# Two fused graph-attention layers with residual layernorm: hand-synchronised five-engine pipeline over 32 row tiles

A Trainium2 kernel in raw Bass, reviewed for correctness before it was run.

## The reference

~~~python
import numpy as np
import jax
import jax.numpy as jnp
def _softmax(x, axis=-1):
    return jax.nn.softmax(x, axis=axis)
def _gelu(x):
    return jax.nn.gelu(x, approximate=True)
def _silu(x):
    return jax.nn.silu(x)
def _sigmoid(x):
    return jax.nn.sigmoid(x)
def _layernorm(x, axis=-1, eps=1e-05):
    m = jnp.mean(x, axis=axis, keepdims=True)
    v = jnp.var(x, axis=axis, keepdims=True)
    return (x - m) / jnp.sqrt(v + eps)
def _scatter_add(tgt, idx, src, axis=0):
    return tgt.at[idx].add(src)
def _segment_sum(src, seg, n):
    return jax.ops.segment_sum(src, seg, n)
kernel_name = 'mk_adj_resnorm_d2_adj_r2_6525d8'
def setup_inputs(seed: int=0):
    np.random.seed(seed)
    _w = jnp.asarray
    def _rec_inputs():
        import jax
        import jax.numpy as jnp
        _gk = jax.random.key(seed)
        x = -0.000929 + 1 * jax.random.normal(jax.random.fold_in(_gk, 1), (4096, 128), jnp.float32)
        _w = (1.0 + jnp.arange(4096, dtype=jnp.float32)) ** (-0.5)
        _w = _w / _w.mean()
        _pij = jnp.clip(0.00195312 * _w[:, None] * _w[None, :], 0.0, 1.0)
        _a = jax.random.uniform(jax.random.fold_in(_gk, 2), (4096, 4096)) < _pij
        adj = _a.astype(jnp.int32)
        return (x, adj)
    x, adj = _rec_inputs()
    def _L0_gnn_setup():
        import jax, jax.numpy as jnp
        import numpy as np
        N = 4096
        IN = 128
        OUT = 128
        THR = 0.0001
        ALPHA = 0.2
        NEG = -1000000000.0
        key = jax.random.key(seed)
        k1, k2, k3, k4 = jax.random.split(key, 4)
        inp = jax.random.normal(k1, (N, IN), jnp.float32)
        W = jax.random.normal(k2, (IN, OUT), jnp.float32) * (1.414 * np.sqrt(2.0 / (IN + OUT)))
        a = jax.random.normal(k3, (2 * OUT, 1), jnp.float32) * (1.414 * np.sqrt(2.0 / (2 * OUT + 1)))
        adj = jax.random.randint(k4, (N, N), 0, 2, jnp.int32)
        return {'input': inp, 'W': W, 'a': a, 'adj': adj, 'M': N}
    _L0_gnn_all = _L0_gnn_setup()
    _L0_gnn_in = {k: v for k, v in _L0_gnn_all.items() if k in ('W', 'a')}
    del _L0_gnn_all
    def _L1_gnn_setup():
        import jax, jax.numpy as jnp
        import numpy as np
        NEG_BIG = -9000000000000000.0
        LEAKY_SLOPE = 0.2
        key = jax.random.key(seed)
        k1, k2, k3 = jax.random.split(key, 3)
        N, M, D = (4096, 4096, 128)
        qs = jax.random.normal(k1, (N, D), dtype=jnp.float32)
        ks = jax.random.normal(k2, (M, D), dtype=jnp.float32)
        HpGraph_e_k = jax.random.randint(k3, (N, M), 0, 2, dtype=jnp.int32)
        return {'qs': qs, 'ks': ks, 'HpGraph_e_k': HpGraph_e_k}
    _L1_gnn_all = _L1_gnn_setup()
    _L1_gnn_in = {k: v for k, v in _L1_gnn_all.items() if k in ('ks',)}
    del _L1_gnn_all
    return {'x': x, 'adj': adj, 'L0_gnn_W': _L0_gnn_in['W'], 'L0_gnn_a': _L0_gnn_in['a'], 'L1_gnn_ks': _L1_gnn_in['ks']}
def reference(x, adj, L0_gnn_W, L0_gnn_a, L1_gnn_ks):
    import jax
    import jax.numpy as jnp
    def _L0_gnn_ref(input, W, a, adj, M):
        import jax, jax.numpy as jnp
        import numpy as np
        N = 4096
        IN = 128
        OUT = 128
        THR = 0.0001
        ALPHA = 0.2
        NEG = -1000000000.0
        h = input @ W
        a_src = a[:OUT, 0]
        a_dst = a[OUT:, 0]
        e = jax.nn.leaky_relu((h[:M] @ a_src)[:, None] + (h @ a_dst)[None, :], negative_slope=ALPHA)
        valid = (adj[:M] > 0) & (h.sum(axis=1) != 0)[None, :]
        att = jax.nn.softmax(jnp.where(valid, e, NEG), axis=1)
        att = jnp.where(valid, att, 0.0)
        L = valid.sum(axis=1).astype(h.dtype)
        top = att.max(axis=1)
        attention = jnp.where(att >= THR, att, 0.0) * L[:, None]
        attention = jnp.where((top > THR)[:, None], attention, 0.0)
        h_prime = attention @ h
        return jax.nn.elu(h[:M] + h_prime)
    def _L1_gnn_ref(qs, ks, HpGraph_e_k):
        import jax, jax.numpy as jnp
        import numpy as np
        NEG_BIG = -9000000000000000.0
        LEAKY_SLOPE = 0.2
        scores = jnp.einsum('nd,md->nm', qs, ks)
        scores = jax.nn.leaky_relu(scores, negative_slope=LEAKY_SLOPE)
        scores = jnp.where(HpGraph_e_k > 0, scores, NEG_BIG)
        attn = jax.nn.softmax(scores, axis=1)
        return jnp.einsum('nm,md->nd', attn, ks)
    x = _layernorm(x + _L0_gnn_ref(x, L0_gnn_W, L0_gnn_a, adj, 4096), axis=-1)
    x = _layernorm(x + _L1_gnn_ref(x, L1_gnn_ks, adj), axis=-1)
    return x
_drawn_inputs = setup_inputs
def setup_inputs(seed=0):
    import zlib
    import numpy as np
    out = dict(_drawn_inputs(seed))
    spreads = {}
    factors = {}
    for name, (base, spread) in spreads.items():
        noise = np.random.default_rng([zlib.crc32(name.encode()), seed]).standard_normal(out[name].shape)
        drawn = base * np.exp(spread * noise) if base else spread * noise
        out[name] = jnp.asarray(drawn.astype(out[name].dtype))
    for name, factor in factors.items():
        out[name] = (out[name] * factor).astype(out[name].dtype)
    return out
~~~

## The kernel

A first version; none has passed the check yet.

The kernel computes both attention layers in one pass. In slot t, layer 0 of row tile t runs beside layer 1 of tile t-1, the final normalisation of tile t-2 and the mask and bias preparation of tile t+1. Score and transpose chunks rotate through three two-bank PSUM slots, and bank 6 and bank 7 hold the two output accumulators. Edges enter as an additive -2^100 mask, leaky ReLU is folded into a max or ReLU plus a scale, and layer-1 scores use split fp16 products for near-fp32 accuracy. In the slots, cross-engine and same-engine dependencies are carried by counting semaphores whose targets are computed from the tile number.

~~~python
from contextlib import ExitStack
import concourse.bass as bass
from concourse import mybir
P = 128
CHUNK = 1024
BANK = 512
SLOTS = 3
SLOPE = 0.2
THR = 1e-4
EPS = 1e-5
NO_EDGE = 2.0 ** 100
ZERO_ROW = 2.0 ** 60
NO_ROW_MAX = 2.0 ** 50
ALU = mybir.AluOpType
ACT = mybir.ActivationFunctionType
AX = mybir.AxisListType
F32 = mybir.dt.float32
F16 = mybir.dt.float16
BF16 = mybir.dt.bfloat16
I32 = mybir.dt.int32
class Tile:
    def __init__(self, pair, off=0):
        self.pair, self.off = pair, off
    def __add__(self, k):
        return Tile(self.pair, self.off + k)
    @property
    def n(self):
        return self.pair * 2 + self.off
    @property
    def par(self):
        return self.off % 2
    @property
    def half(self):
        return self.pair + self.off // 2
    def count(self, per, k=0):
        return self.pair * (2 * per) + (self.off * per + k)
def graph_layers(nc, x, adj, W, a, ks, out):
    N, D = x.shape
    TILES = N // P
    BLOCKS = N // P
    CHUNKS = N // CHUNK
    PER = CHUNK // P
    assert D == P and TILES % 2 == 0 and CHUNKS == 4
    adj_rows = adj.rearrange("(t p) n -> t p n", p=P)
    x_rows = x.rearrange("(t p) d -> t p d", p=P)
    out_rows = out.rearrange("(t p) d -> t p d", p=P)
    with ExitStack() as ctx:
        def sb(name, shape, dt):
            return ctx.enter_context(nc.sbuf_tensor(name, shape, dt))
        def sem(name):
            return ctx.enter_context(nc.semaphore(name))
        def sem2(name):
            return [sem(name + "_even"), sem(name + "_odd")]
        adj_sb = [sb(f"adj_sb{i}", [P, N], I32) for i in range(2)]
        mask = [sb(f"mask{i}", [P, N], BF16) for i in range(2)]
        att0 = [sb(f"att0_{i}", [P, N], F32) for i in range(2)]
        att1 = sb("att1", [P, N], F32)
        att0T = sb("att0T", [P, N], F32)
        att1T = sb("att1T", [P, N], F32)
        d_all = sb("d_all", [P, N], F32)
        h_all = sb("h_all", [P, BLOCKS, D], F32)
        k_all = sb("k_all", [P, BLOCKS, D], F32)
        kT = sb("kT", [P, 2, N], F16)
        x_all = att0[1][:, :].rearrange("p (b d) -> p b d", d=D)
        xT = att1
        hT = att0T
        zero_row = att0[0]
        ident = sb("ident", [P, P], F32)
        ones = sb("ones", [P, P], F32)
        w_sb = sb("w_sb", [P, D], F32)
        a_sb = sb("a_sb", [P, 2], F32)
        a_dst_wide = sb("a_dst_wide", [P, P], F32)
        s_all = sb("s_all", [P, TILES], F32)
        neg_s_all = sb("neg_s_all", [P, TILES], F32)
        ident_b = sb("ident_b", [P, P], BF16)
        any_zero_f = sb("any_zero_f", [P, 1], F32)
        any_zero = sb("any_zero", [P, 1], I32)
        def pair(name, shape, dt=F32):
            return [sb(f"{name}{i}", shape, dt) for i in range(2)]
        top0 = pair("top0", [P, 1])
        neg0 = pair("neg0", [P, 1])
        lneg0 = pair("lneg0", [P, 1])
        bias0 = pair("bias0", [P, 1])
        absent = pair("absent", [P, 1])
        zeroed = pair("zeroed", [P, 1])
        z0 = pair("z0", [P, 1])
        cut0 = pair("cut0", [P, 1])
        z0_safe = pair("z0_safe", [P, 1])
        rz0 = pair("rz0", [P, 1])
        passes = pair("passes", [P, 1])
        edges = pair("edges", [P, 1])
        degree = pair("degree", [P, 1])
        coef0 = pair("coef0", [P, 1])
        top1 = pair("top1", [P, CHUNKS])
        bias1 = pair("bias1", [P, 1])
        z1 = pair("z1", [P, 1])
        rz1 = pair("rz1", [P, 1])
        x_sb = pair("x_sb", [P, D])
        y = pair("y", [P, D])
        y_neg = pair("y_neg", [P, D])
        y_exp = pair("y_exp", [P, D])
        y_pos = pair("y_pos", [P, D])
        y_posx = pair("y_posx", [P, D])
        res0 = pair("res0", [P, D])
        stat0 = pair("stat0", [P, 6])
        mv0 = pair("mv0", [P, 2])
        rstd0 = pair("rstd0", [P, 1])
        x1 = pair("x1", [P, D])
        qT = sb("qT", [P, 2, P], F16)
        res1 = pair("res1", [P, D])
        stat1 = pair("stat1", [P, 6])
        mv1 = pair("mv1", [P, 2])
        rstd1 = pair("rstd1", [P, 1])
        var0 = pair("var0", [P, 1])
        var1 = pair("var1", [P, 1])
        minus_half = sb("minus_half", [P, 1], F32)
        x2 = pair("x2", [P, D])
        work = ctx.enter_context(nc.psum_tensor("work", [P, SLOTS, CHUNK], F32))
        bank6 = ctx.enter_context(nc.psum_tensor("bank6", [P, BANK], F32))
        bank7 = ctx.enter_context(nc.psum_tensor("bank7", [P, BANK], F32))
        acc0 = bank6[:, 0:D]
        qT_ps = bank6[:, D:2 * D]
        s_ps = bank6[:, 2 * D:2 * D + TILES]
        acc1 = bank7[:, 0:D]
        adj_in, x_in, out_sent = sem2("adj_in"), sem2("x_in"), sem2("out_sent")
        small_in, xall_in, kall_in = sem("small_in"), sem("xall_in"), sem("kall_in")
        consts_zeroed, consts_ready, a_wide_ready = sem("consts_zeroed"), sem("consts_ready"), sem("a_wide_ready")
        setup_filled, setup_act, setup_dve = sem("setup_filled"), sem("setup_act"), sem("setup_dve")
        s_filled, s_ready = sem("s_filled"), sem("s_ready")
        zero_found, zero_max, zero_flag = sem("zero_found"), sem("zero_max"), sem("zero_flag")
        neg_s_ready, ident_b_ready = sem("neg_s_ready"), sem("ident_b_ready")
        mask_built, masked0, neg0_ready, lneg0_ready = sem("mask_built"), sem("masked0"), sem("neg0_ready"), sem("lneg0_ready")
        bias0_ready, bent0 = sem("bias0_ready"), sem("bent0")
        exp0 = sem("exp0")
        cut0_ready, z0_safe_ready, rz0_ready, cut_done = sem("cut0_ready"), sem("z0_safe_ready"), sem("rz0_ready"), sem("cut_done")
        passes_ready, edges_ready, degree_ready, coef0_ready = (
            sem("passes_ready"), sem("edges_ready"), sem("degree_ready"), sem("coef0_ready"))
        turned0, copied0, summed0 = sem("turned0"), sem("copied0"), sem("summed0")
        y_ready, y_neg_ready, y_exp_ready, y_pos_ready, y_posx_ready = (
            sem("y_ready"), sem("y_neg_ready"), sem("y_exp_ready"), sem("y_pos_ready"), sem("y_posx_ready"))
        res0_ready, stat0_ready, mv0_ready, rstd0_ready, x1_ready = (
            sem("res0_ready"), sem("stat0_ready"), sem("mv0_ready"), sem("rstd0_ready"), sem("x1_ready"))
        q_turned, q_high, q_low = sem("q_turned"), sem("q_high"), sem("q_low")
        scored, relu1, bent1, bias1_ready, exp1 = sem("scored"), sem("relu1"), sem("bent1"), sem("bias1_ready"), sem("exp1")
        turned1, copied1, summed1 = sem("turned1"), sem("copied1"), sem("summed1")
        rz1_ready, res1_ready, stat1_ready, mv1_ready, rstd1_ready, x2_ready = (
            sem("rz1_ready"), sem("res1_ready"), sem("stat1_ready"), sem("mv1_ready"),
            sem("rstd1_ready"), sem("x2_ready"))
        passed = sem("passed")
        var0_ready, var1_ready, minus_half_ready = sem("var0_ready"), sem("var1_ready"), sem("minus_half_ready")
        block = ctx.enter_context(nc.Block())
        def cols(c):
            return slice(c * CHUNK, (c + 1) * CHUNK)
        X_AT, K_AT, HT_AT, H_AT, D_AT = 0, CHUNKS, 2 * CHUNKS, 3 * CHUNKS, 4 * CHUNKS
        D_CHUNKS = N // BANK
        def wait_emptied(eng, n):
            if n < 0:
                return
            if n >= D_AT:
                eng.wait_ge(setup_dve, CHUNKS + n - D_AT + 1)
            elif K_AT <= n < HT_AT:
                eng.wait_ge(setup_dve, n - K_AT + 1)
            else:
                eng.wait_ge(setup_act, n + 1)
        def wait_apart(eng, semaphore, value):
            eng.wait_ge(semaphore, value)
            eng.sem_inc(passed, 1)
        def run_slots(eng, slot):
            slot(Tile(0, 0), ahead=True, layer0=True, layer1=False, last=False)
            slot(Tile(0, 1), ahead=True, layer0=True, layer1=True, last=False)
            with eng.Fori(1, TILES // 2 - 1) as i:
                slot(Tile(i, 0), ahead=True, layer0=True, layer1=True, last=True)
                slot(Tile(i, 1), ahead=True, layer0=True, layer1=True, last=True)
            end = Tile(TILES // 2 - 1, 0)
            slot(end, ahead=True, layer0=True, layer1=True, last=True)
            slot(end + 1, ahead=False, layer0=True, layer1=True, last=True)
            slot(end + 2, ahead=False, layer0=False, layer1=True, last=True)
            slot(end + 3, ahead=False, layer0=False, layer1=False, last=True)
        @block.sync
        def _(sp):
            sp.dma_start(x_all, x.rearrange("(b p) d -> p b d", p=P)).then_inc(xall_in, 16)
            sp.dma_start(w_sb[:, :], W).then_inc(small_in, 16)
            for i in range(2):
                sp.dma_start(a_sb[:, i:i + 1], a[i * D:(i + 1) * D, :]).then_inc(small_in, 16)
            sp.dma_start(k_all[:, :, :], ks.rearrange("(b p) d -> p b d", p=P)).then_inc(kall_in, 16)
            for t in range(2):
                sp.dma_start(adj_sb[t][:, :], adj_rows[t]).then_inc(adj_in[t], 16)
            sp.dma_start(x_sb[0][:, :], x_rows[0]).then_inc(x_in[0], 16)
            def load_adj(t):
                sp.wait_ge(bias0_ready, t.count(1, -1))
                sp.dma_start(adj_sb[t.par][:, :], adj_rows[t.n]).then_inc(adj_in[t.par], 16)
            def slot(t, ahead, layer0, layer1, last):
                if ahead:
                    if last or layer1:
                        sp.wait_ge(y_posx_ready, t.count(1))
                    sp.dma_start(x_sb[(t + 1).par][:, :], x_rows[(t + 1).n]).then_inc(x_in[(t + 1).par], 16)
                if last:
                    w = t + -2
                    sp.wait_ge(x2_ready, w.count(1, 1))
                    sp.dma_start(out_rows[w.n], x2[w.par][:, :]).then_inc(out_sent[w.par], 16)
            def slot_with_adj(t, **kinds):
                slot(t, **kinds)
                load_adj(t + 3)
            sp_first = [dict(ahead=True, layer0=True, layer1=False, last=False),
                        dict(ahead=True, layer0=True, layer1=True, last=False)]
            steady = dict(ahead=True, layer0=True, layer1=True, last=True)
            load_adj(Tile(0, 2))
            slot_with_adj(Tile(0, 0), **sp_first[0])
            slot_with_adj(Tile(0, 1), **sp_first[1])
            with sp.Fori(1, TILES // 2 - 2) as i:
                slot_with_adj(Tile(i, 0), **steady)
                slot_with_adj(Tile(i, 1), **steady)
            end = Tile(TILES // 2 - 2, 0)
            slot_with_adj(end, **steady)
            slot(end + 1, **steady)
            slot(end + 2, **steady)
            slot(end + 3, ahead=False, layer0=True, layer1=True, last=True)
            slot(end + 4, ahead=False, layer0=False, layer1=True, last=True)
            slot(end + 5, ahead=False, layer0=False, layer1=False, last=True)
            for p in range(2):
                sp.wait_ge(out_sent[p], 16 * (TILES // 2))
        @block.tensor
        def _(pe):
            def turn_x(c):
                wait_emptied(pe, X_AT + c - SLOTS)
                for b in range(PER):
                    mm = pe.transpose(work[:, (X_AT + c) % SLOTS, b * P:(b + 1) * P], x_all[:, c * PER + b, :],
                                      ident[:, :])
                mm.then_inc(setup_filled, 1)
            def turn_k(c):
                wait_emptied(pe, K_AT + c - SLOTS)
                for b in range(PER):
                    mm = pe.transpose(work[:, (K_AT + c) % SLOTS, b * P:(b + 1) * P], k_all[:, c * PER + b, :],
                                      ident[:, :])
                mm.then_inc(setup_filled, 1)
            def make_hT(c):
                pe.wait_ge(setup_act, X_AT + c + 1)
                wait_emptied(pe, HT_AT + c - SLOTS)
                for b in range(CHUNK // BANK):
                    lo = c * CHUNK + b * BANK
                    mm = pe.matmul(work[:, (HT_AT + c) % SLOTS, b * BANK:(b + 1) * BANK], w_sb[:, :],
                                   xT[:, lo:lo + BANK], start=True, stop=True)
                mm.then_inc(setup_filled, 1)
            def make_h(c):
                pe.wait_ge(setup_act, HT_AT + c + 1)
                wait_emptied(pe, H_AT + c - SLOTS)
                for b in range(PER):
                    lo = (c * PER + b) * P
                    mm = pe.transpose(work[:, (H_AT + c) % SLOTS, b * P:(b + 1) * P], hT[:, lo:lo + P], ident[:, :])
                mm.then_inc(setup_filled, 1)
            def make_d(c):
                wait_emptied(pe, D_AT + c - SLOTS)
                rhs = hT[:, c * BANK:(c + 1) * BANK]
                pe.matmul(work[:, (D_AT + c) % SLOTS, 0:BANK], ones[:, :], rhs, start=True, stop=True)
                pe.matmul(work[:, (D_AT + c) % SLOTS, BANK:CHUNK], a_dst_wide[:, :], rhs, start=True,
                          stop=True).then_inc(setup_filled, 1)
            pe.wait_ge(consts_ready, 2)
            pe.wait_ge(xall_in, 16)
            for c in range(CHUNKS):
                turn_x(c)
            pe.wait_ge(kall_in, 16)
            for c in range(CHUNKS):
                turn_k(c)
            pe.wait_ge(small_in, 48)
            for c in range(CHUNKS):
                make_hT(c)
            for c in range(CHUNKS):
                make_h(c)
            for b in range(BLOCKS):
                mm = pe.matmul(s_ps[:, b:b + 1], hT[:, b * P:(b + 1) * P], a_sb[:, 0:1], start=True, stop=True)
            mm.then_inc(s_filled, 1)
            pe.wait_ge(a_wide_ready, 1)
            for c in range(D_CHUNKS):
                make_d(c)
            pe.wait_ge(setup_dve, CHUNKS + D_CHUNKS)
            pe.wait_ge(ident_b_ready, 1)
            def score(u, c, first):
                pe.wait_ge(q_high, u.count(1, 1))
                pe.wait_ge(q_low, u.count(1, 1))
                if c < SLOTS:
                    if not first:
                        pe.wait_ge(copied1, u.count(4, c - 2))
                else:
                    pe.wait_ge(bent1, u.count(4, 1))
                pieces = [(work[:, c % SLOTS, b * BANK:(b + 1) * BANK],
                           slice(c * CHUNK + b * BANK, c * CHUNK + (b + 1) * BANK)) for b in range(CHUNK // BANK)]
                for o, part in pieces:
                    pe.matmul(o, ident_b[:, :], mask[u.par][:, part], start=True, stop=False)
                for o, part in pieces:
                    pe.matmul(o, qT[:, 0, :], kT[:, 0, part], start=False, stop=False)
                    pe.matmul(o, qT[:, 0, :], kT[:, 1, part], start=False, stop=False)
                for o, part in pieces:
                    mm = pe.matmul(o, qT[:, 1, :], kT[:, 0, part], start=False, stop=True)
                mm.then_inc(scored, 1)
            def turn0(t, c, layer1):
                pe.wait_ge(cut_done, t.count(2, 1 + c // 2))
                if c < 3:
                    if layer1:
                        pe.wait_ge(bent1, (t + -1).count(4, c + 2))
                else:
                    pe.wait_ge(copied0, t.count(4, 1))
                for b in range(PER):
                    lo = (c * PER + b) * P
                    mm = pe.transpose(work[:, (4 + c) % SLOTS, b * P:(b + 1) * P], att0[t.par][:, lo:lo + P],
                                      ident[:, :])
                mm.then_inc(turned0, 1)
            def sum0(t, c, layer1):
                pe.wait_ge(copied0, t.count(4, c + 1))
                if c == 0 and layer1:
                    pe.wait_ge(y_ready, t.count(1))
                for b in range(PER):
                    k = c * PER + b
                    mm = pe.matmul(acc0, att0T[:, k * P:(k + 1) * P], h_all[:, k, :], start=(k == 0),
                                   stop=(k == BLOCKS - 1))
                mm.then_inc(summed0, 1)
            def turn1(u, c, layer0):
                pe.wait_ge(exp1, u.count(1, 1))
                if c < 3:
                    if layer0:
                        pe.wait_ge(copied0, (u + 1).count(4, c + 2))
                else:
                    pe.wait_ge(copied1, u.count(4, 1))
                for b in range(PER):
                    lo = (c * PER + b) * P
                    mm = pe.transpose(work[:, (8 + c) % SLOTS, b * P:(b + 1) * P], att1[:, lo:lo + P], ident[:, :])
                mm.then_inc(turned1, 1)
            def sum1(u, c, first):
                pe.wait_ge(copied1, u.count(4, c + 1))
                if c == 0 and not first:
                    pe.wait_ge(res1_ready, u.count(1))
                for b in range(PER):
                    k = c * PER + b
                    mm = pe.matmul(acc1, att1T[:, k * P:(k + 1) * P], k_all[:, k, :], start=(k == 0),
                                   stop=(k == BLOCKS - 1))
                mm.then_inc(summed1, 1)
            def turn_q(t):
                pe.wait_ge(x1_ready, t.count(1, 1))
                pe.transpose(qT_ps, x1[t.par][:, :], ident[:, :]).then_inc(q_turned, 1)
            def slot(t, ahead, layer0, layer1, last):
                u = t + -1
                if layer1:
                    for c in range(CHUNKS):
                        score(u, c, not last)
                if layer0:
                    turn0(t, 0, layer1)
                    turn0(t, 1, layer1)
                    sum0(t, 0, layer1)
                    turn0(t, 2, layer1)
                    sum0(t, 1, layer1)
                    turn0(t, 3, layer1)
                    sum0(t, 2, layer1)
                if layer1:
                    turn1(u, 0, layer0)
                if layer0:
                    sum0(t, 3, layer1)
                if layer1:
                    turn1(u, 1, layer0)
                    sum1(u, 0, not last)
                    turn1(u, 2, layer0)
                    sum1(u, 1, not last)
                    turn1(u, 3, layer0)
                    sum1(u, 2, not last)
                if layer0:
                    turn_q(t)
                if layer1:
                    sum1(u, 3, not last)
            run_slots(pe, slot)
        @block.scalar
        def _(act):
            for c in range(CHUNKS):
                act.wait_ge(setup_filled, X_AT + c + 1)
                nc.scalar.copy(xT[:, cols(c)], work[:, (X_AT + c) % SLOTS, :]).then_inc(setup_act, 1)
            for c in range(CHUNKS):
                act.wait_ge(setup_filled, K_AT + c + 1)
                nc.scalar.copy(kT[:, 0, cols(c)], work[:, (K_AT + c) % SLOTS, :]).then_inc(setup_act, 1)
            for c in range(CHUNKS):
                act.wait_ge(setup_filled, HT_AT + c + 1)
                nc.scalar.copy(hT[:, cols(c)], work[:, (HT_AT + c) % SLOTS, :]).then_inc(setup_act, 1)
            for c in range(CHUNKS):
                act.wait_ge(setup_filled, H_AT + c + 1)
                nc.scalar.copy(h_all[:, c * PER:(c + 1) * PER, :], work[:, (H_AT + c) % SLOTS, :].rearrange(
                    "p (b d) -> p b d", d=D)).then_inc(setup_act, 1)
            def raise0(f):
                act.wait_ge(bent0, f.count(1, 1))
                act.wait_ge(bias0_ready, f.count(1, 1))
                b = att0[f.par]
                nc.scalar.activation(b[:, :], b[:, :], ACT.Exp, bias=bias0[f.par][:, :], scale=1.0 - SLOPE,
                                     accum_out=z0[f.par][:, :]).then_inc(exp0, 1)
            def copy0(t, c, layer1):
                act.wait_ge(turned0, t.count(4, c + 1))
                if layer1:
                    act.wait_ge(summed0, (t + -1).count(4, c + 1))
                nc.scalar.copy(att0T[:, cols(c)], work[:, (4 + c) % SLOTS, :]).then_inc(copied0, 1)
            def relu_part1(u, c):
                act.wait_ge(scored, u.count(4, c + 1))
                if c == 0:
                    act.wait_ge(turned1, u.count(4))
                nc.scalar.activation(att1[:, cols(c)], work[:, c % SLOTS, :], ACT.Relu,
                                     scale=1.0 / SLOPE - 1.0).then_inc(relu1, 1)
            def raise1(u):
                act.wait_ge(bent1, u.count(4, 4))
                act.wait_ge(bias1_ready, u.count(1, 1))
                nc.scalar.activation(att1[:, :], att1[:, :], ACT.Exp, bias=bias1[u.par][:, :],
                                     accum_out=z1[u.par][:, :]).then_inc(exp1, 1)
            def copy1(u, c, first):
                act.wait_ge(turned1, u.count(4, c + 1))
                if not first:
                    act.wait_ge(summed1, (u + -1).count(4, c + 1))
                nc.scalar.copy(att1T[:, cols(c)], work[:, (8 + c) % SLOTS, :]).then_inc(copied1, 1)
            def elu_exp(t):
                act.wait_ge(y_neg_ready, t.count(1, 1))
                nc.scalar.activation(y_exp[t.par][:, :], y_neg[t.par][:, :], ACT.Exp).then_inc(y_exp_ready, 1)
            def q_high_part(t):
                act.wait_ge(q_turned, t.count(1, 1))
                nc.scalar.copy(qT[:, 0, :], qT_ps).then_inc(q_high, 1)
            raise0(Tile(0))
            def slot(t, ahead, layer0, layer1, last):
                u, f = t + -1, t + 1
                if layer1:
                    for c in range(CHUNKS):
                        relu_part1(u, c)
                if layer0:
                    copy0(t, 0, layer1)
                    copy0(t, 1, layer1)
                if layer0:
                    copy0(t, 2, layer1)
                    copy0(t, 3, layer1)
                if layer1:
                    raise1(u)
                    copy1(u, 0, not last)
                if layer0:
                    elu_exp(t)
                if layer1:
                    copy1(u, 1, not last)
                if ahead:
                    raise0(f)
                if layer1:
                    copy1(u, 2, not last)
                    copy1(u, 3, not last)
                if layer0:
                    q_high_part(t)
            run_slots(act, slot)
        @block.vector
        def _(dve):
            dve.wait_ge(small_in, 48)
            dve.wait_ge(consts_ready, 2)
            nc.vector.tensor_scalar(a_dst_wide[:, :], ones[:, :], a_sb[:, 1:2], None, ALU.mult).then_inc(a_wide_ready, 1)
            nc.vector.memset(zeroed[0][:, :], 0.0)
            nc.vector.memset(zeroed[1][:, :], 0.0)
            nc.vector.tensor_copy(ident_b[:, :], ident[:, :]).then_inc(ident_b_ready, 1)
            for c in range(CHUNKS):
                dve.wait_ge(setup_act, K_AT + c + 1)
                nc.vector.tensor_tensor(kT[:, 1, cols(c)], work[:, (K_AT + c) % SLOTS, :], kT[:, 0, cols(c)],
                                        ALU.subtract).then_inc(setup_dve, 1)
            dve.wait_ge(s_filled, 1)
            nc.vector.tensor_copy(s_all[:, :], s_ps).then_inc(s_ready, 1)
            nc.vector.tensor_scalar(neg_s_all[:, :], s_ps, -1.0, None, ALU.mult).then_inc(neg_s_ready, 1)
            for c in range(D_CHUNKS):
                dve.wait_ge(setup_filled, D_AT + c + 1)
                part = slice(c * BANK, (c + 1) * BANK)
                nc.vector.tensor_scalar(zero_row[:, part], work[:, (D_AT + c) % SLOTS, 0:BANK], 0.0, None,
                                        ALU.is_equal).then_inc(zero_found, 1)
                dve.wait_ge(zero_found, c + 1)
                nc.vector.scalar_tensor_tensor(d_all[:, part], zero_row[:, part], -ZERO_ROW,
                                               work[:, (D_AT + c) % SLOTS, BANK:CHUNK], ALU.mult,
                                               ALU.add).then_inc(setup_dve, 1)
            nc.vector.reduce_max(any_zero_f[:, :], zero_row[:, :], AX.X).then_inc(zero_max, 1)
            dve.wait_ge(zero_max, 1)
            nc.vector.tensor_copy(any_zero[:, :], any_zero_f[:, :]).then_inc(zero_flag, 1)
            dve.wait_ge(zero_flag, 1)
            dve.wait_ge(s_ready, 1)
            dve.wait_ge(neg_s_ready, 1)
            has_zero_rows = dve.value_load(any_zero[0:1, 0:1], min_val=0, max_val=1)
            dve.wait_ge(setup_dve, CHUNKS + D_CHUNKS)
            def ahead_of(f, first):
                p = f.par
                dve.wait_ge(adj_in[p], f.half * 16 + 16)
                nc.vector.tensor_scalar(mask[p][:, :], adj_sb[p][:, :], 0.0, -NO_EDGE, ALU.is_le,
                                        ALU.mult).then_inc(mask_built, 1)
                dve.wait_ge(mask_built, f.count(1, 1))
                if not first:
                    wait_apart(dve, turned0, f.count(4, -4))
                nc.vector.tensor_tensor_reduce(att0[p][:, :], mask[p][:, :], d_all[:, :], SLOPE / (1.0 - SLOPE),
                                               -3.0e38, ALU.add, ALU.max, top0[p][:, :]).then_inc(masked0, 1)
                dve.wait_ge(masked0, f.count(1, 1))
                nc.vector.scalar_tensor_tensor(att0[p][:, :], d_all[:, :], neg_s_all[:, bass.ds(f.n, 1)],
                                               att0[p][:, :], ALU.max, ALU.add,
                                               accum_out=absent[p][:, :]).then_inc(bent0, 1)
                nc.vector.tensor_scalar(neg0[p][:, :], top0[p][:, :], -(1.0 - SLOPE) / SLOPE,
                                        s_all[:, bass.ds(f.n, 1)], ALU.mult, ALU.subtract).then_inc(neg0_ready, 1)
                dve.wait_ge(neg0_ready, f.count(1, 1))
                nc.vector.scalar_tensor_tensor(lneg0[p][:, :], neg0[p][:, :], SLOPE, neg0[p][:, :], ALU.mult,
                                               ALU.min).then_inc(lneg0_ready, 1)
                wait_apart(dve, bent0, f.count(1, 1))
                with nc.vector.If(has_zero_rows):
                    nc.vector.tensor_scalar(adj_sb[p][:, :].bitcast(F32), att0[p][:, :],
                                            -ZERO_ROW * SLOPE / (1.0 - SLOPE), 0.0, ALU.is_equal, ALU.add,
                                            accum_out=zeroed[p][:, :])
                dve.wait_ge(lneg0_ready, f.count(1, 1))
                nc.vector.tensor_scalar(bias0[p][:, :], lneg0[p][:, :], NO_ROW_MAX, s_all[:, bass.ds(f.n, 1)],
                                        ALU.min, ALU.add).then_inc(bias0_ready, 1)
            def cut(t):
                p = t.par
                dve.wait_ge(exp0, t.count(1, 1))
                nc.vector.tensor_scalar(cut0[p][:, :], z0[p][:, :], THR, None, ALU.mult).then_inc(cut0_ready, 1)
                nc.vector.tensor_scalar(z0_safe[p][:, :], z0[p][:, :], 1e-30, None, ALU.max).then_inc(z0_safe_ready, 1)
                dve.wait_ge(cut0_ready, t.count(1, 1))
                for half in range(2):
                    part = slice(half * (N // 2), (half + 1) * (N // 2))
                    nc.vector.scalar_tensor_tensor(att0[p][:, part], att0[p][:, part], cut0[p][:, :],
                                                   att0[p][:, part], ALU.is_ge, ALU.mult).then_inc(cut_done, 1)
                dve.wait_ge(z0_safe_ready, t.count(1, 1))
                nc.vector.reciprocal(rz0[p][:, :], z0_safe[p][:, :]).then_inc(rz0_ready, 1)
            def bend1(u, c):
                wait_apart(dve, relu1, u.count(4, c + 1))
                nc.vector.tensor_tensor_reduce(att1[:, cols(c)], work[:, c % SLOTS, :], att1[:, cols(c)], SLOPE,
                                               -3.0e38, ALU.add, ALU.max,
                                               top1[u.par][:, c:c + 1]).then_inc(bent1, 1)
            def maximum1(u):
                dve.wait_ge(bent1, u.count(4, 4))
                nc.vector.tensor_reduce(bias1[u.par][:, :], top1[u.par][:, :], AX.X, ALU.max,
                                        negate=True).then_inc(bias1_ready, 1)
            def residual0(t):
                p = t.par
                dve.wait_ge(summed0, t.count(4, 4))
                dve.wait_ge(coef0_ready, t.count(1, 1))
                nc.vector.scalar_tensor_tensor(y[p][:, :], acc0, coef0[p][:, :], h_all[:, t.n, :], ALU.mult,
                                               ALU.add).then_inc(y_ready, 1)
            def norm0(t):
                p = t.par
                dve.wait_ge(res0_ready, t.count(1, 1))
                nc.vector.bn_stats(stat0[p][:, :], res0[p][:, :]).then_inc(stat0_ready, 1)
                wait_apart(dve, stat0_ready, t.count(1, 1))
                nc.vector.bn_aggr(mv0[p][:, :], stat0[p][:, :]).then_inc(mv0_ready, 1)
            def q_low_part(t):
                dve.wait_ge(q_high, t.count(1, 1))
                nc.vector.tensor_tensor(qT[:, 1, :], qT_ps, qT[:, 0, :], ALU.subtract).then_inc(q_low, 1)
            def finish1(w):
                p = w.par
                dve.wait_ge(exp1, w.count(1, 1))
                nc.vector.reciprocal(rz1[p][:, :], z1[p][:, :]).then_inc(rz1_ready, 1)
                dve.wait_ge(rz1_ready, w.count(1, 1))
                dve.wait_ge(summed1, w.count(4, 4))
                nc.vector.scalar_tensor_tensor(res1[p][:, :], acc1, rz1[p][:, :], x1[p][:, :], ALU.mult,
                                               ALU.add).then_inc(res1_ready, 1)
                dve.wait_ge(res1_ready, w.count(1, 1))
                nc.vector.bn_stats(stat1[p][:, :], res1[p][:, :]).then_inc(stat1_ready, 1)
                wait_apart(dve, stat1_ready, w.count(1, 1))
                nc.vector.bn_aggr(mv1[p][:, :], stat1[p][:, :]).then_inc(mv1_ready, 1)
            ahead_of(Tile(0), True)
            def slot(t, ahead, layer0, layer1, last):
                u, f, w = t + -1, t + 1, t + -2
                if layer0:
                    cut(t)
                if last:
                    finish1(w)
                if layer1:
                    for c in range(CHUNKS):
                        bend1(u, c)
                    maximum1(u)
                if ahead:
                    ahead_of(f, not layer1)
                if layer0:
                    residual0(t)
                    norm0(t)
                if layer0:
                    q_low_part(t)
            run_slots(dve, slot)
        @block.gpsimd
        def _(pool):
            nc.gpsimd.memset(minus_half[:, :], -0.5).then_inc(minus_half_ready, 1)
            nc.gpsimd.memset(ones[:, :], 1.0).then_inc(consts_ready, 1)
            nc.gpsimd.memset(ident[:, :], 0.0).then_inc(consts_zeroed, 1)
            pool.wait_ge(consts_zeroed, 1)
            nc.gpsimd.affine_select(out=ident[:, :], in_=ident[:, :], compare_op=ALU.not_equal, fill=1.0, base=0,
                                    pattern=[[-1, P]], channel_multiplier=1).then_inc(consts_ready, 1)
            def coefficient(t):
                p = t.par
                wait_apart(pool, bias0_ready, t.count(1, 1))
                nc.gpsimd.tensor_scalar(edges[p][:, :], absent[p][:, :], 1.0 / (NO_EDGE * SLOPE / (1.0 - SLOPE)),
                                        float(N), ALU.mult, ALU.add).then_inc(edges_ready, 1)
                wait_apart(pool, edges_ready, t.count(1, 1))
                nc.gpsimd.tensor_scalar(degree[p][:, :], edges[p][:, :], zeroed[p][:, :], None,
                                        ALU.subtract).then_inc(degree_ready, 1)
                wait_apart(pool, rz0_ready, t.count(1, 1))
                nc.gpsimd.tensor_scalar(passes[p][:, :], rz0[p][:, :], THR, None, ALU.is_gt).then_inc(passes_ready, 1)
                pool.wait_ge(degree_ready, t.count(1, 1))
                wait_apart(pool, passes_ready, t.count(1, 1))
                nc.gpsimd.tensor_scalar(coef0[p][:, :], degree[p][:, :], rz0[p][:, :], passes[p][:, :], ALU.mult,
                                        ALU.mult).then_inc(coef0_ready, 1)
            def elu(t):
                p = t.par
                wait_apart(pool, y_ready, t.count(1, 1))
                nc.gpsimd.tensor_scalar(y_neg[p][:, :], y[p][:, :], 0.0, None, ALU.min).then_inc(y_neg_ready, 1)
                nc.gpsimd.tensor_scalar(y_pos[p][:, :], y[p][:, :], 0.0, -1.0, ALU.max, ALU.add).then_inc(y_pos_ready, 1)
                pool.wait_ge(y_pos_ready, t.count(1, 1))
                pool.wait_ge(x_in[p], t.half * 16 + 16)
                nc.gpsimd.tensor_tensor(y_posx[p][:, :], y_pos[p][:, :], x_sb[p][:, :], ALU.add).then_inc(y_posx_ready, 1)
                pool.wait_ge(y_posx_ready, t.count(1, 1))
                pool.wait_ge(y_exp_ready, t.count(1, 1))
                nc.gpsimd.tensor_tensor(res0[p][:, :], y_posx[p][:, :], y_exp[p][:, :], ALU.add).then_inc(res0_ready, 1)
            def normalise0(t):
                p = t.par
                wait_apart(pool, mv0_ready, t.count(1, 1))
                nc.gpsimd.tensor_scalar(var0[p][:, :], mv0[p][:, 1:2], EPS, None, ALU.add).then_inc(var0_ready, 1)
                pool.wait_ge(var0_ready, t.count(1, 1))
                nc.gpsimd.tensor_tensor(rstd0[p][:, :], var0[p][:, :], minus_half[:, :],
                                        ALU.pow).then_inc(rstd0_ready, 1)
                wait_apart(pool, rstd0_ready, t.count(1, 1))
                nc.gpsimd.tensor_scalar(x1[p][:, :], res0[p][:, :], mv0[p][:, 0:1], rstd0[p][:, :], ALU.subtract,
                                        ALU.mult).then_inc(x1_ready, 1)
            def normalise1(w, first):
                p = w.par
                wait_apart(pool, mv1_ready, w.count(1, 1))
                nc.gpsimd.tensor_scalar(var1[p][:, :], mv1[p][:, 1:2], EPS, None, ALU.add).then_inc(var1_ready, 1)
                pool.wait_ge(var1_ready, w.count(1, 1))
                nc.gpsimd.tensor_tensor(rstd1[p][:, :], var1[p][:, :], minus_half[:, :],
                                        ALU.pow).then_inc(rstd1_ready, 1)
                pool.wait_ge(rstd1_ready, w.count(1, 1))
                if not first:
                    wait_apart(pool, out_sent[p], w.half * 16)
                nc.gpsimd.tensor_scalar(x2[p][:, :], res1[p][:, :], mv1[p][:, 0:1], rstd1[p][:, :], ALU.subtract,
                                        ALU.mult).then_inc(x2_ready, 1)
            pool.wait_ge(minus_half_ready, 1)
            def slot(t, ahead, layer0, layer1, last):
                if last:
                    normalise1(t + -2, False)
                if layer0:
                    coefficient(t)
                    elu(t)
                    normalise0(t)
            run_slots(pool, slot)
def kernel(x, adj, L0_gnn_W, L0_gnn_a, L1_gnn_ks):
    import numpy as np
    import concourse.bacc as bacc
    from concourse.bass_utils import run_bass_kernel_spmd
    nc = bacc.Bacc("TRN2", target_bir_lowering=False, num_devices=1)
    given = {"x": x, "adj": adj, "W": L0_gnn_W, "a": L0_gnn_a, "ks": L1_gnn_ks}
    arrays = {name: np.ascontiguousarray(v) for name, v in given.items()}
    aps = [nc.dram_tensor(name, v.shape, mybir.dt.from_np(v.dtype), kind="ExternalInput").ap()
           for name, v in arrays.items()]
    out = nc.dram_tensor("out", arrays["x"].shape, F32, kind="ExternalOutput").ap()
    graph_layers(nc, *aps, out)
    r = run_bass_kernel_spmd(nc, [arrays], core_ids=[0])
    return r.results[0]["out"]
~~~

## The check

The check is the build for the chip, then a run in the instruction-level simulator with its race detector on. The run must end, and the outputs must be finite and agree with the reference within bounds. The ways it can end:

A. it passes
B. a data race: two accesses to the same memory (SBUF, PSUM or DRAM) that nothing orders, a PSUM bank conflict among them
C. a semaphore race: a wait that different increments can meet, or an increment or clear that is not ordered with a wait and can change what the wait sees
D. deadlock or hang: instructions wait on each other for ever, whether the build finds the cycle, the simulator stops, or the run times out
E. NaN or inf turns up in an output or on the way
F. wrong values: finite, but they differ from the reference by more than the check allows
G. a read of memory that was never written or still holds another tile's data, or an access out of bounds
H. the build refuses the kernel: no space, an operand or instruction that the hardware rules do not allow, or a check of the builder such as low-precision accumulation
I. the chip stops the program with an error

## The review, before the run

**PSUM slots.** Each slot issues 12 chunks: score 0-3, turn0 4-7, turn1 8-11, each in PSUM slot index%3. Each must wait until the chunk three earlier is drained.
- `score` waits `copied1 >= 4u+c-2`, which covers turn1 chunks 1, 2, 3 of u-1. Its c=3 waits `bent1 >= 4u+1`.
- `turn0` waits `bent1 >= 4(t-1)+c+2`, and its c=3 waits `copied0 >= 4t+1`.
- `turn1` waits `copied0 >= 4(u+1)+c+2`, and its c=3 waits `copied1 >= 4u+1`.
- The first `score` has no `copied1` wait. It is safe because `sum0(0,3)` already required `copied0 >= 4`.
- In the drain slot without layer 0, `exp1` implies all four `bent1`.
- Setup follows the same rule: `wait_emptied` maps the 24 chunks correctly, and K chunks use `setup_dve` because DVE reads after ACT.

**Banks 6 and 7.** Bank 6 holds acc0, qT_ps and s_ps.
- `sum0(t,0)` follows `y_ready >= t` and the `q_low` wait in `score`.
- `turn_q` follows `x1_ready`, so its start flag cannot disturb an open acc0 group.
- ACT reads qT_ps first, and DVE reads it only after `q_high`.
- `sum1(u,0)` waits `res1_ready >= u`, so acc1 has been read.

**SBUF reuse.**
- mask[p] is rewritten after the four `bend1` of the tile that shares it. `bend1` follows `relu1`, which follows `scored`, so PE has finished reading it.
- att0[p] is rewritten after `turned0 >= 4(f-1)`. att1 waits `turned1 >= 4u`. att0T and att1T wait on the matching `summed` chunk.
- adj tile t+3 waits `bias0_ready >= t+2`, the last user of that buffer.
- x_sb waits `y_posx_ready >= t`, and x2 waits `out_sent >= 16*half`.
- x1, res1, absent, coef0 and mv1 have no direct release. They are ordered by chains: `normalise1(t)` precedes `normalise0(t+2)` on Pool, and `residual0` waits `coef0_ready`. Each chain closes.
- The setup aliases (x_all, xT, hT, zero_row) are last read before the waits that release their overwriters.

**Counts and loops.** SP unrolls 0-1, loops 2-27 and finishes 28-33. The other engines loop 2-29. Adj loads reach exactly tile 31. `par` and `half` give the right values at offsets -2 and -1. Final `out_sent` is 256 per parity. `small_in` is waited at its full 48. Each adj, x and out semaphore has its earlier DMA confirmed before the next starts. `passed` has two producers but no waiter.

**Deadlock.** Following slot t, ACT `elu_exp` needs `sum0(t,3)`, which needs only `turn1(u,0)` and `copy0`. `sum1(u,2)` needs `raise0(f)`, whose `ahead_of(f)` precedes `residual0`. `turn_q` does not wait on ACT's `q_high_part`. No cycle appears.

**Same-engine reads.** The VectorE page of the Trainium skill says program order does not protect a read-after-write on DVE. `mask_built`, `masked0`, `neg0_ready`, `lneg0_ready`, `stat0_ready` and `rz1_ready` are each waited for.

**Numerics.** 0.8*att0+s equals leaky_relu(s+d). About two percent of low-weight rows have no edges.
- In layer 0, exp gives 0, `z0_safe` gives rz0=1e30 and degree is exactly 0, so coef0 is 0.
- In layer 1, every entry is the same -0.2*2^100, exp(0)=1 and the result is the mean of ks, as in the reference.
- `absent` sums exact multiples of -2^98, so edge counts are exact. Nothing reaches infinity.
- The dropped low-by-low fp16 product is negligible.

**Uninitialised reads.** `zeroed` is memset. The `If` body is skipped unless some row of h sums to zero.

**Least trust: SBUF space.** Twelve fp32-sized or equal 16 KiB areas come to 192 KiB, counting the two bf16 masks as one. Row buffers and constants add about 13 KiB. About 56 tiny tensors at 32 bytes add under 2 KiB. The sum is near 206.8 KiB, against the roughly 208 KiB usable on the skill's SBUF page. It fits with about 1 KiB left, but coarser padding would break it. Instruction legality (`tensor_tensor_reduce` with a bf16 and an fp32 input, Pool `pow`) is the second doubt.

A 73%, B 7%, C 2%, D 3%, E 1%, F 4%, G 1%, H 8%, I 1%
Forecast: A

## The result

The version passed the check.

## Why

The check passed. No earlier try and no run with a part left out is shown, so the reasons below come from the code.

**Rotation of `work`.** A tile uses twelve chunks on three PSUM slots.
- `score` chunk 3 reuses the slot of chunk 0. It waits `pe.wait_ge(bent1, u.count(4, 1))`, and `bend1` is the last reader of a score chunk because it itself waits for `relu1`. A wait on `relu1` instead would have let PE overwrite a bank that VectorE was still reading.
- The first `score` skips `copied1`. That is safe because `sum0(0, 3)` on the same engine already waited `copied0 >= 4`.

**Open accumulation groups.** `score` keeps two groups open, but each 512-column piece fills its own bank, so one `start=True` does not clear the other's written bits. Two pieces inside one bank would have lost the first one's mask term.

**Bank 6.** `acc0` and `qT_ps` share it.
- `turn_q` waits `x1_ready`, which comes after `y_ready`, so `acc0` is finished and read.
- The next `sum0` comes behind `score`, whose `pe.wait_ge(q_low, u.count(1, 1))` shows that ScalarE and VectorE have both read `qT_ps`. Without the `q_low` wait, `score` could read the low half of `qT` before VectorE has written it; the bank itself would still be held, because `turn0` before `sum0` waits for a `cut_done` that VectorE raises after `q_low_part`.

**Buffers without their own release.** `x1[p]` of tile w is last read in `finish1(w)`. It is rewritten by `normalise0(w + 2)`, which waits `mv0_ready`. VectorE issues that `norm0` after `finish1(w)` in the same slot. `absent[p]` is held by `residual0` waiting `coef0_ready` before the next `ahead_of`. Removing that wait would leave VectorE's read of `coef0` unordered; `absent` would still be held by `norm0` waiting `res0_ready`, which GpSimd raises after `coefficient`.

**Trip counts.** SP runs tiles 0 and 1, then i = 1 to 13 (tiles 2 to 27), then 28 to 33. The last `load_adj`, in slot 28, asks for tile 31. The other engines loop i = 1 to 14 (tiles 2 to 29). Loop bound `TILES // 2 - 1` on SP, with the same tail, would have run past the adjacency rows.

**Numbers.** The mask values 0 and -2^100 are exact in bf16.
- In layer 1, `(s + 4·relu(s))·0.2` is the leaky ReLU.
- In layer 0, `0.8·att0 + s` is the same function.
- `absent` adds multiples of -2^98. Everything smaller is absorbed once one non-edge is present, so the degree is exact.
- A row without edges has `z0 = 0`, `rz0 = 1e30` and degree 0, so `coef0` is 0. Without `z0_safe`, it would have been 0 times infinity.
- The expected degree of the last rows is about 4, so roughly half a percent of all rows, about 20, should be empty. The draw itself is not printed.

**Space and legality.** The pass shows that this layout, about 207 KiB per partition by the review's count, fits. It also shows that the builder takes `tensor_tensor_reduce` with a bf16 and an fp32 input and `pow` on GpSimd.

**Not settled.** The body of `with nc.vector.If(has_zero_rows):` needs a row of h summing to exactly zero. With normal draws it is almost certainly not run. Its writes to `adj_sb` and `zeroed` carry no increment and rest on VectorE order before `bias0_ready`. The margin against the error bound is not shown either.

## On a chip

The Trainium skill's ScalarE page reports errors of up to 165 ULP for exp, so an entry very near 1e-4 of its row sum may fall on the other side of `ALU.is_ge` than in the reference. That the unsignalled writes in the `If` body land before `bias0_ready` is untested on a chip; this rests on the code.

## The review in hindsight

The forecast was right. The step that decided it was following the twelve chunks over three slots with the real wait values, including the exception on the first trip: "The first `score` has no `copied1` wait. It is safe because `sum0(0,3)` already required `copied0 >= 4`." The closed chains for `x1`, `absent` and `mv1`, and the trip counts for SP against the other engines, removed the next suspicions.

The least-trusted place was chosen sensibly. The SBUF sum of about 206.8 KiB recounts correctly with its assumed 32 bytes per tiny tensor and leaves about 1 KiB, and only a build could settle it. The second doubt, instruction legality, was honestly left open.

Two small points remain. "About two percent of low-weight rows have no edges" is right near the last rows, where the expected degree is about 4; over all rows it is about half a percent. And "The `If` body is skipped unless some row of h sums to zero" stops there: it does not ask what orders that body's writes with GpSimd's read of `zeroed` and with the next adjacency load. Neither affects this result.

## What to carry to other kernels

When several kinds of chunk rotate through a few PSUM slots, number them in one sequence and check that each writer waits for the last reader of the chunk that held its slot, with the first and last trips done separately. For a buffer without its own release, write out the chain of waits from last reader to next writer; a wait placed for other data may be what closes it. Keep concurrently open accumulation groups in different banks, since a start flag clears the written bits of its whole bank on the partition quadrants it writes. A pass says little about a branch the inputs do not enter.
